# A change to a kernel

A Trainium2 kernel in raw Bass. Each change is traced through the code before it is run; then its result is given, and at the end why.

## The inputs

From the reference program:

~~~python
kernel_name = 'mk_gps_d1_gnn_r8_7e26f8'
~~~

The reference program's inputs, by name, type and shape:

~~~text
x: float32 [6250, 256]
src: int32 [206250]
dst: int32 [206250]
L0_gnn_W: float32 [256, 256]
L0_gnn_attn_l: float32 [1, 8, 32]
L0_gnn_attn_r: float32 [1, 8, 32]
L0_gnn_bias: float32 [256]
L0_mix_W_qkv: float32 [256, 768]
L0_mix_b_qkv: float32 [768]
L0_mix_W_out: float32 [256, 256]
L0_mix_b_out: float32 [256]
L0_ffn_Wr: float32 [256, 8]
L0_ffn_br: float32 [8]
L0_ffn_W1: float32 [8, 256, 512]
L0_ffn_b1: float32 [8, 512]
L0_ffn_W2: float32 [8, 512, 256]
L0_ffn_b2: float32 [8, 256]
L0_ffn_gamma: float32 [256]
L0_ffn_beta: float32 [256]
~~~

## The kernel

This version passes the check below. Parts that the changes do not touch are left out, as marked.

~~~python
import math
from contextlib import ExitStack
import concourse.bass as bass
from concourse import mybir
F32 = mybir.dt.float32
BF16 = mybir.dt.bfloat16
I32 = mybir.dt.int32
ALU = mybir.AluOpType
ACT = mybir.ActivationFunctionType
AX = mybir.AxisListType
RMAX = bass.bass_isa.ReduceOp.max
P = 128
N = 6250
C = 256
H = 8
HC = C // H
KC = C // P
NT = -(-N // P)
LAST = N - (NT - 1) * P
E = 206250
G = 2
EG = G * P
U = -(-E // EG)
STEPS = U + NT - 1
SB = 4
LAG = 2
HS = SB // 2
MB = [3, 4]
TB = SB * G
NB = -(-STEPS // SB)
A1 = 8
R3 = 3
IT = NB // R3
KCH = -(-(NB * SB + SB) // P)
KS = KCH * P
UCH = -(-U // P)
UF = U // P
ROW = 448
ROWS = [4, 5, 6, 7][-(KS // ROW):]
NONE = 16384
TW = C + H
PARTS = 3
AW = 2 * H
NE = 8
F = 512
FC = F // P
TOP = 2
CAPACITY = float(math.ceil(N * 1.25 / NE))
SLOPE = 0.2
LN_EPS = 1e-5
EPS_DIV = 1e-7
EPS_NORM = 1e-12
TINY = 1e-30
SPREAD = 40.0
BIG = 1e30
XP = 7
NXP = NT // XP
XH = 4 * XP
XD = NT - 10
FG = 3
HB = [2, 3, 7, 2, 3, 7, 2, 3]
HB_BEFORE = [-1, 0, -2] + [f - 2 for f in range(3, len(HB))]
NG = NT // FG
A2_LAST = NT - 1
KV = A2_LAST + 1
B_FIRST = KV + 1
B_LAST = B_FIRST + (NT - 1) // R3
assert NB == IT * R3 + 1 and NT == FG * NG + 1 and (NT - 1) % R3 == 0 and (NT - 1) % A1 == 0 and B_LAST < IT
assert (R3 * SB) % len(MB) == 0 and KS % ROW == 0
def wait(eng, sem, count):
    if isinstance(count, int) and count <= 0:
        return
    eng.wait_ge(sem, count)
class Chain:
    def __init__(self, eng, sem, base=0):
        self.eng, self.sem, self.n = eng, sem, base
    def __call__(self, ins):
        ins.then_inc(self.sem, 1)
        self.n = self.n + 1
        self.eng.wait_ge(self.sem, self.n)
def build(nc, x, src, dst, W, attn_l, attn_r, gnn_bias, W_qkv, b_qkv, W_out, b_out,
          Wr, br, W1, b1, W2, b2, gamma, beta, out):
    h_tab = nc.dram_tensor("h_tab", [NT * P, TW], F32).ap()
    xx_d = nc.dram_tensor("xx_d", [NT, P, 2 * C], F32).ap()
    xn_d, xnt_d = xx_d[:, :, 0:C], xx_d[:, :, C:2 * C]
    dst_d = nc.dram_tensor("dst_d", [KS, EG], BF16).ap()
    q2t_d = nc.dram_tensor("q2t_d", [NT, P, C], F32).ap()
    with ExitStack() as ctx:
        def sb(name, shape, dt=F32):
            return ctx.enter_context(nc.sbuf_tensor(name, shape, dt))
        def sem(name):
            return ctx.enter_context(nc.semaphore(name))
        def sems(name, n):
            return [sem(f"{name}{i}") for i in range(n)]
        bank = [ctx.enter_context(nc.psum_tensor(f"bank{i}", [P, 512], F32)) for i in range(8)]
        X = sb("X", [P, NT, C])
        acc = sb("acc", [P, NT * TW])
        WORK = R3 * TB * (TW + P + P // 2)
        work = sb("work", [P, WORK])
# ... lines 100 to 109 left out
        zs = sb("zs", [P, TB, AW])
# ... lines 111 to 113 left out
        ones = sb("ones", [P, P])
# ... lines 115 to 125 left out
        stat = sb("stat", [P, NT, 6])
        sc = sb("sc", [P, 4, NT])
        nq = sb("nq", [P, NT])
        mean = sb("mean", [P, NT])
        rstd = sb("rstd", [P, NT])
# ... lines 131 to 135 left out
        sq = sb("sq", [P, C])
        qs = sb("qs", [P, 8])
        small = sb("small", [P, 32])
# ... lines 139 to 143 left out
        mcol = sb("mcol", [P, KC])
        route = sb("route", [1, 16, NE])
        route_i = sb("route_i", [1, TOP], I32)
# ... lines 147 to 150 left out
        RW = TB * TW
# ... lines 152 to 167 left out
        def view(n):
            nonlocal o
            o += n
            return work[:, o - n:o]
# ... lines 172 to 190 left out
        A_COLS = A1 * (2 * C + C + 2 * H)
        o = 0
        def early(n):
            nonlocal o
            o += n
            return acc[:, o - n:o]
# ... lines 197 to 202 left out
        w1_sb = view(TOP * KC * F).rearrange("p (e k f) -> p e k f", e=TOP, k=KC)
        w2_sb = view(TOP * FC * C).rearrange("p (e f d) -> p e f d", e=TOP, f=FC)
        b1_sb = view(TOP * FC).rearrange("p (e f) -> p e f", e=TOP)
# ... lines 206 to 212 left out
        ystat = view(2 * FG * 6).rearrange("p (a t s) -> p a t s", a=2, s=6)
        ysc = view(2 * 6 * FG).rearrange("p (a s t) -> p a s t", a=2, s=6)
        assert o <= WORK, (o, WORK)
        def acc_tile(t):
            return acc[:, t * TW:(t + 1) * TW]
        var_ready = sem("var_ready")
        root_ready = sem("root_ready")
# ... lines 220 to 226 left out
        dve_own = sem("dve_own")
# ... lines 228 to 274 left out
        hotT_ready = sem("hotT_ready")
        dst_squared = sem("dst_squared")
# ... lines 277 to 305 left out
        msg_scaled = sem("msg_scaled")
        x1_made = sem("x1_made")
        x2_late = sem("x2_late")
        x2_scaled = sem("x2_scaled")
        x2_ready = sem("x2_ready")
        mean_made = sem("mean_made")
        mean_kept = sem("mean_kept")
        logits_made = sem("logits_made")
        soft_in = sem("soft_in")
        soft_out = sem("soft_out")
        route_ready = sem("route_ready")
        w1_loaded = sem("w1_loaded")
        e_loaded = sem("e_loaded")
# ... lines 319 to 334 left out
        XC = (NT - 1) // 6
        NX1, NX = 2 * TOP, 2 * TOP + 2
        NWG, NW = 3, 9
        LN = [(g * A1, g * A1 + A1) for g in range(NT // A1)] + [(NT - 1, NT)]
        LN_AT = [g * A1 + 5 for g in range(NT // A1)]
        TT = 3
        T_CONVERT = 30
        T_TURN = T_CONVERT + 3
        def phases(eng, batch):
            def three(i, side, first=False):
                for q in range(R3):
                    batch(i, q, side, first)
            three(0, "qk")
            with eng.Fori(1, A2_LAST) as i:
                three(i, "qk")
            three(A2_LAST, "qk")
            three(KV, "kv")
            three(B_FIRST, "mix", True)
            with eng.Fori(B_FIRST + 1, B_LAST) as i:
                three(i, "mix")
            three(B_LAST, "mix_end")
            with eng.Fori(B_LAST + 1, IT) as i:
                three(i, "")
            batch(IT, 0, "", False)
        def first_pass(tile):
            for t in range(NT):
                tile(t, t % A1, t // A1)
        def table_chunks(t):
            n = t - T_TURN
            return range(KCH * n // TT, KCH * (n + 1) // TT) if 0 <= n < TT else ()
        def all_stored(eng, sems_):
            for p in range(A1):
                eng.wait_ge(sems_[p], 16 * ((NT - 1 - p) // A1 + 1))
        @block.sync
        def _(sp):
            HX = XC // 2
# ... lines 371 to 381 left out
            def tile(t, p, n):
                sp.wait_ge(xnt_kept, t + 1)
                sp.dma_start(xx_d[t:t + 1].rearrange("o p c -> p (o c)"), xx_a[p]).then_inc(xx_stored[p], 16)
                sp.wait_ge(h_kept, t + 1)
                sp.dma_start(h_tab[t * P:(t + 1) * P, :], h_a[p][:, 0:TW]).then_inc(h_stored[p], 16)
                if t == T_CONVERT + 2:
                    sp.wait_ge(dst_kept, 1)
                    sp.dma_start(dst_d.rearrange("(c p) e -> p c e", p=P), b_dst).then_inc(dst_stored, 16)
            first_pass(tile)
            all_stored(sp, xx_stored)
            def load_dst(b, q):
                sp.dma_start(hotT[q].rearrange("p j e -> p (j e)"),
                             dst_d[bass.ds(b * SB, SB)].rearrange("s e -> (s e)").unsqueeze(0).to_broadcast([P, SB * EG])
                             ).then_inc(dst_in[q], 16)
# ... lines 396 to 401 left out
            def store_q2t(t):
                sp.wait_ge(q2t_kept, t + 1)
                sp.dma_start(q2t_d[bass.ds(t, 1)].rearrange("o p c -> p (o c)"),
                             q2t_c[:].rearrange("p k n -> p (k n)")).then_inc(q2t_stored, 16)
            def batch(i, q, side, first):
# ... lines 407 to 410 left out
                if side == "qk" and q == 0:
                    wait(sp, qk_made, i)
                    sp.dma_start(xnt_c[:].rearrange("p k n -> p (k n)"),
                                 xnt_d[bass.ds(i, 1)].rearrange("o p c -> p (o c)")).then_inc(xnt_loaded, 16)
                    wait(sp, kx_added, i)
                    sp.sem_inc(load_begun, 1)
                    sp.dma_start(xn_c[:, 0:C], xn_d[bass.ds(i, 1)].rearrange("o p c -> p (o c)")).then_inc(xn_loaded, 16)
                    if not (isinstance(i, int) and i == 0):
                        store_q2t(i - 1)
                if side == "kv" and q == 0:
                    store_q2t(NT - 1)
                if side == "mix" or (side == "mix_end" and q == 0):
# ... lines 423 to 426 left out
                    wait(sp, mix_made, t - R3 + 1)
                    sp.dma_start(mix_in[q][0], xnt_d[bass.ds(t, 1)].rearrange("o p c -> p (o c)")).then_inc(mix_loaded[q], 16)
                    sp.dma_start(mix_in[q][1], q2t_d[bass.ds(t, 1)].rearrange("o p c -> p (o c)")).then_inc(mix_loaded[q], 16)
            phases(sp, batch)
            for q in range(R3):
                sp.wait_ge(dst_in[q], 16 * (IT + 1))
            sp.wait_ge(x2_ready, 1)
            sp.dma_start(gb[:, 0, :], gamma.unsqueeze(0).to_broadcast([P, C])).then_inc(e_loaded, 16)
            sp.dma_start(gb[:, 1, :], beta.unsqueeze(0).to_broadcast([P, C])).then_inc(e_loaded, 16)
            sp.wait_ge(route_ready, 1)
            which = [sp.value_load(route_i[0:1, e:e + 1], min_val=0, max_val=NE - 1) for e in range(TOP)]
            for e, n in enumerate(which):
                sp.dma_start(w1_sb[:, e], W1[bass.ds(n, 1)].rearrange("o (k p) f -> p (o k) f", p=P)).then_inc(w1_loaded, 16)
                sp.dma_start(b1_sb[:, e, :], b1[bass.ds(n, 1)].rearrange("o (f p) -> p (o f)", p=P),
                             allow_slow_non_contiguous=True).then_inc(w1_loaded, 16)
            for e, n in enumerate(which):
                sp.dma_start(b2r[:, e, :], b2[bass.ds(n, 1)]).then_inc(e_loaded, 16)
                sp.dma_start(w2_sb[:, e], W2[bass.ds(n, 1)].rearrange("o (f p) d -> p (o f) d", p=P)).then_inc(e_loaded, 16)
            def store(g, p):
                sp.wait_ge(y_ready, g + 1)
                if isinstance(g, int) and g == NG:
                    sp.dma_start(out[g * FG * P:N, :], y[p][0:LAST, 0, :]).then_inc(out_stored[p], 16)
                    return
                sp.dma_start(out[bass.ds(g * FG * P, FG * P), :].rearrange("(t p) c -> p t c", p=P),
                             y[p][:, :, :]).then_inc(out_stored[p], 16)
# ... lines 452 to 454 left out
            store(NG, 0)
            sp.wait_ge(out_stored[0], 16 * (NG // 2 + 1))
            sp.wait_ge(out_stored[1], 16 * (NG // 2))
        @block.gpsimd
        def _(pool):
            nc.gpsimd.memset(ident[:], 0.0).then_inc(id_set, 1)
            nc.gpsimd.memset(ones[:], 1.0).then_inc(id_set, 1)
            pool.wait_ge(id_set, 1)
            nc.gpsimd.affine_select(out=ident[:], in_=ident[:], compare_op=ALU.not_equal, fill=1.0, base=0,
                                    pattern=[[-1, P]], channel_multiplier=1).then_inc(id_set, 1)
# ... lines 465 to 469 left out
            w4 = wqkv[:, :, 0:2 * C].rearrange("p k (a n) -> p k a n", a=2)
            pool.wait_ge(w_summed, 2)
            link(pl.tensor_scalar(small[:, 8:12], small[:, 0:4], -1.0 / C, None, ALU.mult))
            link(pl.tensor_scalar(small[0:1, 12:14], small[0:1, 4:6], -1.0 / C, None, ALU.mult))
# ... lines 474 to 479 left out
            pool.sem_inc(wqk_ready, 1)
            pool.wait_ge(ucol_ready, 1)
            for c in range(KCH):
                for g, table in ((g_src, src), (g_dst, dst)):
                    nc.gpsimd.indirect_dma_start(
                        out=g[:, c, :], out_offset=None, in_=table,
                        in_offset=bass.IndirectOffsetOnAxis(ap=ucol_i[:, c:c + 1], axis=0)).then_inc(steps_gathered, 16)
            pool.wait_ge(ext_ready, 1)
            nc.gpsimd.partition_all_reduce(amax[:, 1, :], amax[:, 0, :], P, RMAX).then_inc(ext_all, 1)
            all_stored(pool, h_stored)
            pool.wait_ge(dst_stored, 16)
            def batch(i, q, side, first):
                b = i * R3 + q
                pool.wait_ge(idx_ready, b + 1)
                for j in range(TB):
                    if j % G == 0:
                        wait(pool, summed, SB * (b - R3) + j // G + 1)
                        pool.sem_inc(step_begun, 1)
                    nc.gpsimd.indirect_dma_start(
                        out=ring[q][:, j, :], out_offset=None, in_=h_tab,
                        in_offset=bass.IndirectOffsetOnAxis(ap=idx[:, q, j:j + 1], axis=0)).then_inc(gathered[q], 16)
                if isinstance(i, int) and i == 0 and q == R3 - 1:
                    pool.wait_ge(flag_ready, 1)
                    wide = pool.value_load(flag[0:1, 0:1], min_val=0, max_val=1)
                    with pool.If(wide > 0):
                        seg_gathers()
            def seg_gathers():
                with pool.Fori(0, NB * TB) as j:
                    pool.wait_ge(seg_hot, j + 1)
                    nc.gpsimd.tensor_copy(seg_i[:], srcT[:, bass.ds(j, 1)]).then_inc(seg_idx, 1)
                    pool.wait_ge(seg_idx, j + 1)
                    pool.sem_inc(seg_begun, 1)
                    nc.gpsimd.indirect_dma_start(
                        out=seg_rows, out_offset=None, in_=h_tab,
                        in_offset=bass.IndirectOffsetOnAxis(ap=seg_i[:, 0:1], axis=0)).then_inc(seg_in, 16)
                pool.wait_ge(seg_hot, NB * TB + 1)
            phases(pool, batch)
            def stage(g, p, n):
                wait(pool, x2_turned, g - 1)
                a3 = acc[:].rearrange("p (t w) -> p t w", w=TW)
                nc.gpsimd.tensor_copy(x2s[p][:, 0:n, :], a3[:, bass.ds(g * FG, n), 0:C]).then_inc(x2_staged, 1)
            pool.wait_ge(x2_ready, XD)
            pool.wait_ge(x2_late, NT - XD)
            stage(0, 0, FG)
            stage(1, 1, FG)
            with pool.Fori(1, NG // 2) as i:
                stage(i * 2, 0, FG)
                stage(i * 2 + 1, 1, FG)
            stage(NG, 0, 1)
        @block.scalar
        def _(act):
# ... lines 531 to 543 left out
            ):
                act.dma_start(dst_ap, src_ap).then_inc(loaded, 16)
            def root(n, r):
                act.wait_ge(var_ready, n + 1)
                nc.scalar.activation(r, r, ACT.Sqrt).then_inc(root_ready, 1)
            act.wait_ge(lastd_clear, 1)
            nc.scalar.copy(acc[:, A_COLS:], small[:, 31:32].to_broadcast([P, NT * TW - A_COLS])).then_inc(acc_zero, 1)
            def turned_xn(t, p, n):
                act.wait_ge(xn_turned, t + 1)
                wait(act, h_made, t - A1 + 1)
                wait(act, xx_stored[p], n * 16)
                nc.scalar.copy(xnt_a[p].rearrange("p k n -> p (k n)"), bank[p % 2][:, 0:C]).then_inc(xnt_kept, 1)
            def tile(t, p, n):
                if t + 1 < NT:
# ... lines 558 to 560 left out
                wait(act, a_kept, t - A1 + 1)
                nc.scalar.copy(h_a[p], bank[2 + p % 2][:, 0:C + 2 * H]).then_inc(h_kept, 1)
                if t in LN_AT:
                    g = LN_AT.index(t) + 1
# ... lines 565 to 576 left out
            def index(b, q):
                nc.scalar.copy(idx[:, q, :], srcT[:, bass.ds(b * TB, TB)]).then_inc(idx_ready, 1)
            def transposed(b, q, n):
                act.wait_ge(dst_in[q], n * 16)
                nc.scalar.activation(hotT[q], hotT[q], ACT.Square, bias=pcol[:]).then_inc(dst_squared, 1)
                act.wait_ge(dst_squared, b + 1)
                nc.scalar.activation(hotT[q], hotT[q], ACT.Relu, bias=ones[:, 0:1], scale=-1.0).then_inc(hotT_ready, 1)
            def weights(b, q):
                act.wait_ge(u_ready, b + 1)
                u = zb[:, q, 0, :].rearrange("p (j h) -> p j h", h=H)
                nc.scalar.activation(pk_ex, u, ACT.Exp).then_inc(ex_ready, 1)
                nc.scalar.activation(ring[q][:, :, C:TW], u, ACT.Exp).then_inc(den_ready, 1)
# ... lines 589 to 591 left out
            act.wait_ge(dst_stored, 16)
            nc.scalar.copy(wvT.rearrange("p k n -> p (k n)"), bank[5][:]).then_inc(wvt_kept, 1)
            for stored in (h_stored, xx_stored):
                all_stored(act, stored)
            act.wait_ge(a_kept, NT)
            act.wait_ge(acc_zero, 1)
            nc.scalar.copy(acc[:, 0:A_COLS], acc[:, A_COLS:2 * A_COLS]).then_inc(acc_zero, 1)
            transposed(0, 0, 1)
            transposed(1, 1, 1)
            weights(0, 0)
            def batch(i, q, side, first):
# ... lines 603 to 609 left out
                if side == "qk":
                    if q == 1:
                        act.wait_ge(qk_made, i + 1)
                        wait(act, q2_turned, i)
                        nc.scalar.activation(q2[:], bank[5][:, 0:C], ACT.Square, accum_out=qs[:, 0:1]).then_inc(q2_squared, 1)
                        nc.scalar.activation(k2[:], bank[5][:, C:2 * C], ACT.Square, accum_out=qs[:, 1:2]).then_inc(q2_squared, 1)
                    if q == 2:
                        act.wait_ge(k2_ready, i + 1)
                        nc.scalar.activation(sq[:], q2[:], ACT.Square, accum_out=nq[:, bass.ds(i, 1)]).then_inc(k2_squared, 1)
                        act.wait_ge(k2_squared, i * 2 + 1)
                        nc.scalar.activation(sq[:], k2[:], ACT.Square).then_inc(k2_squared, 1)
                if (side == "qk" and q == 0 and not (isinstance(i, int) and i == 0)):
                    keep_q2t(i - 1)
                if side == "kv" and q == 0:
                    keep_q2t(NT - 1)
                    act.wait_ge(k2_squared, 2 * NT)
                    nc.scalar.activation(nq[:], nq[:], ACT.Sqrt).then_inc(roots, 1)
                    act.wait_ge(kx_kept, 1)
                    nc.scalar.activation(small[:, 16:16 + KC], kx[:, :, C + 1], ACT.Sqrt).then_inc(roots, 1)
                if side == "kv" and q == 1:
                    act.wait_ge(kx_turned, 1)
                    nc.scalar.copy(wqkv[:].rearrange("p k n -> p (k n)")[:, 0:2 * C], bank[5][:]).then_inc(kxt_kept, 1)
            def keep_q2t(t):
                act.wait_ge(q2_turned, t + 1)
                wait(act, q2t_stored, 16 * t)
                nc.scalar.copy(q2t_c[:].rearrange("p k n -> p (k n)"), bank[5][:, 0:C]).then_inc(q2t_kept, 1)
            phases(act, batch)
            for n, (a, e, e_act) in enumerate(((0, XH, XH), (XH, NT, XD))):
                root(len(LN) + n, rstd[:, a:e])
                act.wait_ge(x2_scaled, n + 1)
                for t in range(a, e_act):
                    nc.scalar.activation(acc_tile(t)[:, 0:C], X[:, t, :], ACT.Identity, bias=sc[:, 3, t:t + 1],
                                         scale=rstd[:, t:t + 1]).then_inc(x2_ready, 1)
            act.wait_ge(mean_made, 1)
            nc.scalar.copy(sq[0:1, :], bank[0][0:1, 0:C]).then_inc(mean_kept, 1)
            act.wait_ge(mean_made, 2)
            nc.scalar.copy(mcol[:], bank[1][:, 16:16 + KC]).then_inc(mean_kept, 1)
            act.wait_ge(soft_in, 1)
            nc.scalar.activation(route[:, 2, :], route[:, 1, :], ACT.Exp).then_inc(soft_out, 1)
            act.wait_ge(soft_in, 2)
            nc.scalar.activation(route[:, 6, :], route[:, 5, :], ACT.Exp).then_inc(soft_out, 1)
            act.wait_ge(soft_in, 3)
            nc.scalar.activation(route[:, 12, 0:1], route[:, 11, 0:1], ACT.Exp).then_inc(soft_out, 1)
            def x2_out(g, p, n):
                act.wait_ge(x2_turned, g + 1)
                for k in range(KC):
                    nc.scalar.copy(x2t[p][:, k, 0:n * P], bank[k][:, 0:n * P]).then_inc(x2t_kept, 1)
            def hidden(g, p, n, roots=True):
                for f in range(TOP * FC):
                    if f == FC and roots:
                        root(g + len(LN), ysc[:, p, 5, :])
                    act.wait_ge(hid_made, g * (TOP * FC) + f + 1)
                    nc.scalar.activation(hT[p][:, f, 0:n * P], bank[HB[f]][:, 0:n * P], ACT.Gelu,
                                         bias=b1_sb[:, f // FC, f % FC:f % FC + 1]).then_inc(hid_kept, 1)
            x2_out(0, 0, FG)
            act.wait_ge(w1_loaded, 16 * NX1)
            hidden(0, 0, FG, False)
            x2_out(1, 1, FG)
# ... lines 668 to 671 left out
                    hidden(i * 2 + p, p, FG)
            x2_out(NG, 0, 1)
            hidden(NG, 0, 1)
            root(NG + len(LN) + 1, ysc[:, 1, 5, :])
            root(NG + len(LN) + 2, ysc[:, 0, 5, 0:1])
        @block.tensor
        def _(pe):
            mm = nc.tensor.matmul
# ... lines 680 to 682 left out
            def xn_in(t, p):
                pe.wait_ge(xn_ready, t + 1)
                wait(pe, xnt_kept, t - 1)
                for k in range(KC):
                    ins = turn(bank[p % 2][:, k * P:(k + 1) * P], xn_a[p][:, k * P:(k + 1) * P], ident[:])
                ins.then_inc(xn_turned, 1)
# ... lines 689 to 736 left out
            def pick(b, q):
                _, ts = nc.values_load_multi_w_load_instructions(
                    t_a2c[0:1, bass.ds(b * SB, SB)], engines=[mybir.EngineType.PE], min_val=0,
                    max_val=(NT - 1) * PARTS * AW, skip_runtime_bounds_check_because="steps' node tiles are clamped")
                pe.wait_ge(hotT_ready, b + 1)
                wait(pe, u_ready, b)
                for j in range(TB):
                    ins = mm(bank[2][:, j * PARTS * AW:(j + 1) * PARTS * AW], hotT[q][:, j, :],
                             a2p[:, bass.ds(ts[j // G], PARTS * AW)], start=True, stop=True)
                ins.then_inc(a2c_picked, 1)
# ... lines 747 to 831 left out
            def x2_in(g, p, n):
                pe.wait_ge(x2_staged, g + 1)
                wait(pe, x2t_kept, g * KC)
                for k in range(KC):
                    for j in range(n):
                        ins = turn(bank[k][:, j * P:(j + 1) * P], x2s[p][:, j, k * P:(k + 1) * P], ident[:])
                ins.then_inc(x2_turned, 1)
            by_act, by_dve = list(range(XH, XD)), list(range(XD, NT))
            order = list(range(XH))
            for k in range(max(len(by_act), len(by_dve))):
                order += by_act[k:k + 1] + by_dve[k:k + 1]
            for k, t in enumerate(order):
                n = LAST if t == NT - 1 else P
                if t < XD:
                    pe.wait_ge(x2_ready, t + 1)
                else:
                    pe.wait_ge(x2_late, t - XD + 1)
                ins = mm(bank[0][0:1, 0:C], ones[0:n, 0:1], acc_tile(t)[0:n, 0:C], start=(k == 0), stop=(k == NT - 1))
            ins.then_inc(mean_made, 1)
            pe.wait_ge(mean_kept, 1)
            for k in range(KC):
                ins = mm(bank[1][:, 16 + k:17 + k], sq[0:1, k * P:(k + 1) * P], ones[0:1, 0:1], start=True, stop=True)
            ins.then_inc(mean_made, 1)
            pe.wait_ge(mean_kept, 2)
            for k in range(KC):
                ins = mm(bank[1][0:1, 0:NE], mcol[:, k:k + 1], wr_sb[:, k, :], start=(k == 0), stop=(k == KC - 1))
            ins.then_inc(logits_made, 1)
            pe.wait_ge(soft_in, 1)
            x2_in(0, 0, FG)
            pe.wait_ge(route_ready, 1)
            mm(bank[4][:, 0:TOP], ones[0:1, :], route[0:1, 14, 0:TOP], start=True, stop=True).then_inc(wsel_made, 1)
            def hidden(g, p, n):
                pe.wait_ge(x2t_kept, (g + 1) * KC)
                for f in range(TOP * FC):
                    before = HB_BEFORE[f]
                    wait(pe, hid_kept, g * (TOP * FC) + before)
                    for k in range(KC):
                        ins = mm(bank[HB[f]][:, 0:n * P], w1_sb[:, f // FC, k, (f % FC) * P:(f % FC + 1) * P],
                                 x2t[p][:, k, 0:n * P], start=(k == 0), stop=(k == KC - 1))
                    ins.then_inc(hid_made, 1)
            def down(g, p, n):
                pe.wait_ge(hid_kept, (g + 1) * (TOP * FC))
                for j in range(n):
                    wait(pe, y_added, g * FG + j - FG + 1)
                    for f in range(TOP * FC):
                        ins = mm(bank[4 + j][:, 0:C], hT[p][:, f, j * P:(j + 1) * P], w2_sb[:, f // FC, f % FC, :],
                                 start=(f == 0), stop=(f == TOP * FC - 1))
                    ins.then_inc(y_made, 1)
            pe.wait_ge(w1_loaded, 16 * NX1)
            hidden(0, 0, FG)
            x2_in(1, 1, FG)
            pe.wait_ge(b2_ready, 1)
            mm(bank[6][:, 0:C], ones[0:1, :], b2r[0:1, 2, :], start=True, stop=True).then_inc(b2_made, 1)
            pe.wait_ge(w2_scaled, 1)
            for g in range(2):
# ... lines 887 to 901 left out
        def _(dve):
            v = nc.vector
            own = Chain(dve, dve_own)
            def ln_var(link, st, s, m, r):
                v.tensor_tensor(s[1], st[:, :, 2], st[:, :, 5], ALU.add).then_inc(link.sem, 1)
                v.tensor_tensor(s[2], st[:, :, 1], st[:, :, 4], ALU.add).then_inc(link.sem, 1)
                link.n = link.n + 2
                link(v.tensor_tensor(s[0], st[:, :, 1], st[:, :, 4], ALU.subtract))
                link(v.scalar_tensor_tensor(out=s[0], in0=s[0], scalar=C / 4.0, in1=s[0], op0=ALU.mult, op1=ALU.mult))
                v.tensor_scalar(m, s[2], 0.5, None, ALU.mult).then_inc(link.sem, 1)
                link.n = link.n + 1
                link(v.tensor_tensor(s[1], s[1], s[0], ALU.add))
                v.tensor_scalar(r, s[1], 1.0 / C, LN_EPS, ALU.mult, ALU.add).then_inc(var_ready, 1)
            def ln_root(link, n, r):
                dve.wait_ge(root_ready, n + 1)
                link(v.reciprocal(r, r))
            def ln_stats(link, n, st, s, m, r):
                ln_var(link, st, s, m, r)
                ln_root(link, n, r)
# ... lines 921 to 935 left out
            def measure(t):
                v.bn_stats(stat[:, t, :], X[:, t, :]).then_inc(x_measured, 1)
            def ln_of(g):
                a, e = LN[g]
                return stat[:, a:e, :], [sc[:, n, a:e] for n in range(4)], mean[:, a:e], rstd[:, a:e]
# ... lines 941 to 966 left out
            def pasts():
                dve.wait_ge(tiles_counted, 1)
                own(v.tensor_tensor(first[0:NT], bank[7][0:NT, 480:481], ucol[0:NT, 0:1], ALU.add))
                v.tensor_scalar(past[0:NT, :], kio[0:NT, :], first[0:NT], None, ALU.is_ge).then_inc(past_ready, 1)
# ... lines 971 to 1016 left out
            def keep(t, p):
                dve.wait_ge(h_kept, t + 1)
                v.tensor_copy(a2c[:, t * AW:(t + 1) * AW], h_a[p][:, C:C + AW]).then_inc(a_kept, 1)
            def convert():
                dve.wait_ge(steps_gathered, 16 * 2 * KCH)
                v.tensor_copy(f_src.rearrange("p c e -> p (c e)"), g_src.rearrange("p c e -> p (c e)")).then_inc(f_ready, 1)
                for c in range(KCH):
                    ins = v.tensor_scalar(f_dst[:, c, :], g_dst[:, c, :], tcol[:, c:c + 1], None, ALU.subtract)
                ins.then_inc(f_ready, 1)
                dve.wait_ge(f_ready, 2)
                v.tensor_copy(b_dst.rearrange("p c e -> p (c e)"), f_dst.rearrange("p c e -> p (c e)")).then_inc(dst_kept, 1)
# ... lines 1028 to 1037 left out
            def one_hots(b, q):
                wait(dve, summed, (b - R3 + 1) * SB)
                v.tensor_tensor(hot[q], iota_b.unsqueeze(1).to_broadcast([P, TB, P]),
                                dstT[:, bass.ds(b * TB, TB)].unsqueeze(2).to_broadcast([P, TB, P]),
                                ALU.is_equal).then_inc(hot_ready, 1)
# ... lines 1043 to 1106 left out
            def exponents(b, q, n):
                dve.wait_ge(gathered[q], n * 16 * TB)
                dve.wait_ge(a2c_picked, b + 1)
                z = [zb[:, q, k, :].rearrange("p (j h) -> p j h", h=H) for k in range(3)]
                pk = bank[2][:, 0:TB * PARTS * AW].rearrange("p (j k a) -> p j a k", k=PARTS, a=AW)
                link = Chain(dve, z_own, b * 4)
                link(v.tensor_reduce(zs[:], pk, AX.X, ALU.add))
                link(v.tensor_tensor(z[0], ring[q][:, :, C:TW], zs[:, :, H:AW], ALU.add))
                link(v.scalar_tensor_tensor(out=z[1], in0=z[0], scalar=SLOPE, in1=z[0], op0=ALU.mult, op1=ALU.max))
                link(v.tensor_tensor(z[2], z[1], zs[:, :, 0:H], ALU.subtract))
                v.tensor_scalar(z[0], z[2], 0.0, None, ALU.min).then_inc(u_ready, 1)
# ... lines 1118 to 1126 left out
                def scale(k):
                    m = ring[q][:, k * 4:k * 4 + 4, 0:C].rearrange("p j (h c) -> p j h c", h=H)
                    ex = pk_ex[:, k * 4:k * 4 + 4, :].unsqueeze(3).to_broadcast([P, 4, H, HC])
                    v.tensor_tensor(m, m, ex, ALU.mult).then_inc(msg_ready, 1)
                def add(s):
                    n = b * SB + s
                    dve.wait_ge(summed, n + 1)
                    wait(dve, added, n)
                    a = acc[:, bass.ds(ts[s + before], TW)]
                    v.tensor_tensor(a, bank[MB[(q * SB + s) % len(MB)]][:, 0:TW], a, ALU.add).then_inc(added, 1)
# ... lines 1137 to 1186 left out
            for n in range(NB * SB - LAG, NB * SB):
# ... lines 1188 to 1190 left out
                a = acc[:, bass.ds(t, TW)]
                v.tensor_tensor(a, bank[MB[n % len(MB)]][:, 0:TW], a, ALU.add).then_inc(added, 1)
            a3 = acc[:].rearrange("p (t w) -> p t w", w=TW)
            dve.wait_ge(added, NB * SB)
            den = a3[:, :, C:TW]
            own(v.tensor_scalar(a1t[:], den, TINY, None, ALU.max))
            own(v.reciprocal(a1t[:], a1t[:]))
            dve.wait_ge(mix_added, 2 * NT)
            for c in range(NXP + 2):
                if c < NXP:
                    m = a3[:, c * XP:(c + 1) * XP, 0:C].rearrange("p t (h c) -> p t h c", h=H)
                    r_ = a1t[:, c * XP:(c + 1) * XP, :].unsqueeze(3).to_broadcast([P, XP, H, HC])
                    v.tensor_tensor(m, m, r_, ALU.mult).then_inc(msg_scaled, 1)
                if 0 < c <= NXP:
                    dve.wait_ge(msg_scaled, c)
                    xc = X[:, (c - 1) * XP:c * XP, :]
                    v.tensor_tensor(xc, xc, a3[:, (c - 1) * XP:c * XP, 0:C], ALU.add).then_inc(x1_made, 1)
                if c > 1:
                    dve.wait_ge(x1_made, c - 1)
                    for t in range((c - 2) * XP, (c - 1) * XP):
                        ins = v.bn_stats(stat[:, t, :], X[:, t, :])
                    own(ins)
                for n, (a, e) in enumerate(((0, XH), (XH, NT))):
                    if e == (c - 1) * XP:
                        ln_stats(own, len(LN) + n, stat[:, a:e, :], [sc[:, k, a:e] for k in range(4)], mean[:, a:e], rstd[:, a:e])
                        own(v.scalar_tensor_tensor(out=sc[:, 3, a:e], in0=mean[:, a:e], scalar=-1.0, in1=rstd[:, a:e],
                                                   op0=ALU.mult, op1=ALU.mult))
                        dve.sem_inc(x2_scaled, 1)
            for t in range(XD, NT):
                v.tensor_scalar(acc_tile(t)[:, 0:C], X[:, t, :], mean[:, t:t + 1], rstd[:, t:t + 1],
                                ALU.subtract, ALU.mult).then_inc(x2_late, 1)
            def r(n, w=NE):
                return route[0:1, n, 0:w]
            io = iota_p[0:1, 0:NE]
# ... lines 1225 to 1249 left out
                if e == 0:
                    own(v.tensor_scalar(r(10), io, route[0:1, 13, e:e + 1], 4.0, ALU.is_equal, ALU.mult))
                    own(v.tensor_tensor(r(7), r(7), r(10), ALU.subtract))
            own(v.tensor_tensor(r(11, 1), r(9, 1), r(8, 1), ALU.subtract))
            dve.sem_inc(soft_in, 1)
            own(v.tensor_copy(route_i[0:1, 0:TOP], route[0:1, 13, 0:TOP]))
            dve.wait_ge(soft_out, 3)
            own(v.tensor_scalar(r(15, 1), r(12, 1), 1.0, None, ALU.add))
            own(v.reciprocal(route[0:1, 14, 0:1], r(15, 1)))
            own(v.tensor_tensor(route[0:1, 14, 1:2], route[0:1, 14, 0:1], r(12, 1), ALU.mult))
            dve.sem_inc(route_ready, 1)
            dve.wait_ge(wsel_made, 1)
            own(v.tensor_copy(wsel[:], bank[4][:, 0:TOP]))
            dve.wait_ge(e_loaded, 16 * NX)
            own(v.tensor_scalar(b2r[:, 2, :], b2r[:, 0, :], wsel[0:1, 0:1], None, ALU.mult))
# ... lines 1265 to 1273 left out
            def finish(g, p, n):
# ... lines 1275 to 1277 left out
                for j in range(n):
                    dve.wait_ge(y_made, g * FG + j + 1)
                    v.tensor_tensor(y[p][:, j, :], bank[4 + j][:, 0:C],
                                    acc[:, bass.ds((g * FG + j) * TW, C)], ALU.add).then_inc(y_added, 1)
                dve.wait_ge(y_added, g * FG + n)
                yy = y[p][:, 0:n, :]
                def wide(a):
                    return a.unsqueeze(1).to_broadcast([P, n, C])
                link(v.tensor_tensor(yy, yy, wide(b2w), ALU.add))
                for j in range(n):
                    ins = v.bn_stats(ystat[:, p, j, :], y[p][:, j, :])
                link(ins)
                ln_stats(link, len(LN) + 2 + g, ystat[:, p, 0:n, :], [ysc[:, p, k, 0:n] for k in range(4)], ysc[:, p, 4, 0:n], ysc[:, p, 5, 0:n])
                for j in range(n):
                    ins = v.tensor_scalar(y[p][:, j, :], y[p][:, j, :], ysc[:, p, 4, j:j + 1], ysc[:, p, 5, j:j + 1],
                                          ALU.subtract, ALU.mult)
                link(ins)
                link(v.tensor_tensor(yy, yy, wide(gb[:, 0, :]), ALU.mult))
                link(v.tensor_tensor(yy, yy, wide(gb[:, 1, :]), ALU.add))
                v.tensor_tensor(yy, yy, X[:, bass.ds(g * FG, n), :], ALU.add).then_inc(y_ready, 1)
            n_links = 12
            finish(0, 0, FG)
# ... lines 1300 to 1304 left out
_IN = ['x', 'src', 'dst', 'L0_gnn_W', 'L0_gnn_attn_l', 'L0_gnn_attn_r', 'L0_gnn_bias', 'L0_mix_W_qkv', 'L0_mix_b_qkv',
       'L0_mix_W_out', 'L0_mix_b_out', 'L0_ffn_Wr', 'L0_ffn_br', 'L0_ffn_W1', 'L0_ffn_b1', 'L0_ffn_W2', 'L0_ffn_b2',
       'L0_ffn_gamma', 'L0_ffn_beta']
def kernel(**inputs):
# ... lines 1309 to 1313 left out
    for name in _IN:
# ... lines 1315 to 1320 left out
        args.append(nc.dram_tensor(name, a.shape, mybir.dt.from_np(a.dtype), kind="ExternalInput").ap())
    args.append(nc.dram_tensor("out", (N, C), F32, kind="ExternalOutput").ap())
# ... lines 1323 to 1326 left out
~~~

## The check

Each version is built for the chip and then run in the instruction-level simulator with its race detector on. The run must end, and the outputs must be finite and agree with the reference within bounds. A version can fail by a data race, a semaphore race, a deadlock, NaN or inf, wrong values, a read of memory that it has not written, or a refusal by the build. The simulator fills memory that was never written with NaN and refuses most reads of bytes that still belong to an earlier tile.

## Change 1, to the kernel above

~~~diff
--- before.py
+++ after.py
@@ -55,8 +55,9 @@
 BIG = 1e30
 XP = 7
 NXP = NT // XP
-XH = 4 * XP
-XD = NT - 10
+XG = [4 * XP, 6 * XP, NT]
+XA = 2
+XD = 18
 FG = 3
 HB = [2, 3, 7, 2, 3, 7, 2, 3]
 HB_BEFORE = [-1, 0, -2] + [f - 2 for f in range(3, len(HB))]
@@ -213,6 +214,7 @@
         ystat = view(2 * FG * 6).rearrange("p (a t s) -> p a t s", a=2, s=6)
         ysc = view(2 * 6 * FG).rearrange("p (a s t) -> p a s t", a=2, s=6)
         assert o <= WORK, (o, WORK)
+        nmr = zs[:].rearrange("p j a -> p (j a)")[:, 0:NT]
         def acc_tile(t):
             return acc[:, t * TW:(t + 1) * TW]
         var_ready = sem("var_ready")
@@ -306,10 +308,13 @@
         msg_scaled = sem("msg_scaled")
         x1_made = sem("x1_made")
         x2_late = sem("x2_late")
+        x1_summed = sem("x1_summed")
         x2_scaled = sem("x2_scaled")
         x2_ready = sem("x2_ready")
+        rm_summed = sem("rm_summed")
         mean_made = sem("mean_made")
         mean_kept = sem("mean_kept")
+        chosen = sem("chosen")
         logits_made = sem("logits_made")
         soft_in = sem("soft_in")
         soft_out = sem("soft_out")
@@ -430,15 +435,15 @@
             phases(sp, batch)
             for q in range(R3):
                 sp.wait_ge(dst_in[q], 16 * (IT + 1))
-            sp.wait_ge(x2_ready, 1)
+            sp.wait_ge(x1_made, 1)
             sp.dma_start(gb[:, 0, :], gamma.unsqueeze(0).to_broadcast([P, C])).then_inc(e_loaded, 16)
             sp.dma_start(gb[:, 1, :], beta.unsqueeze(0).to_broadcast([P, C])).then_inc(e_loaded, 16)
-            sp.wait_ge(route_ready, 1)
-            which = [sp.value_load(route_i[0:1, e:e + 1], min_val=0, max_val=NE - 1) for e in range(TOP)]
-            for e, n in enumerate(which):
-                sp.dma_start(w1_sb[:, e], W1[bass.ds(n, 1)].rearrange("o (k p) f -> p (o k) f", p=P)).then_inc(w1_loaded, 16)
-                sp.dma_start(b1_sb[:, e, :], b1[bass.ds(n, 1)].rearrange("o (f p) -> p (o f)", p=P),
-                             allow_slow_non_contiguous=True).then_inc(w1_loaded, 16)
+            sp.wait_ge(chosen, 1)
+            which = [sp.value_load(route_i[0:1, 0:1], min_val=0, max_val=NE - 1)]
+            sp.dma_start(w1_sb[:, 0], W1[bass.ds(which[0], 1)].rearrange("o (k p) f -> p (o k) f", p=P)).then_inc(w1_loaded, 16)
+            sp.dma_start(b1_sb[:, 0, :], b1[bass.ds(which[0], 1)].rearrange("o (f p) -> p (o f)", p=P),
+                         allow_slow_non_contiguous=True).then_inc(w1_loaded, 16)
+            which.append(sp.value_load(route_i[0:1, 1:2], min_val=0, max_val=NE - 1))
             for e, n in enumerate(which):
                 sp.dma_start(b2r[:, e, :], b2[bass.ds(n, 1)]).then_inc(e_loaded, 16)
                 sp.dma_start(w2_sb[:, e], W2[bass.ds(n, 1)].rearrange("o (f p) d -> p (o f) d", p=P)).then_inc(e_loaded, 16)
@@ -518,10 +523,11 @@
                 wait(pool, x2_turned, g - 1)
                 a3 = acc[:].rearrange("p (t w) -> p t w", w=TW)
                 nc.gpsimd.tensor_copy(x2s[p][:, 0:n, :], a3[:, bass.ds(g * FG, n), 0:C]).then_inc(x2_staged, 1)
+            pool.wait_ge(x2_ready, 2 * FG)
+            stage(0, 0, FG)
+            stage(1, 1, FG)
             pool.wait_ge(x2_ready, XD)
             pool.wait_ge(x2_late, NT - XD)
-            stage(0, 0, FG)
-            stage(1, 1, FG)
             with pool.Fori(1, NG // 2) as i:
                 stage(i * 2, 0, FG)
                 stage(i * 2 + 1, 1, FG)
@@ -634,22 +640,44 @@
                 wait(act, q2t_stored, 16 * t)
                 nc.scalar.copy(q2t_c[:].rearrange("p k n -> p (k n)"), bank[5][:, 0:C]).then_inc(q2t_kept, 1)
             phases(act, batch)
-            for n, (a, e, e_act) in enumerate(((0, XH, XH), (XH, NT, XD))):
-                root(len(LN) + n, rstd[:, a:e])
-                act.wait_ge(x2_scaled, n + 1)
-                for t in range(a, e_act):
-                    nc.scalar.activation(acc_tile(t)[:, 0:C], X[:, t, :], ACT.Identity, bias=sc[:, 3, t:t + 1],
+            def sums(c):
+                act.wait_ge(x1_made, c + 1)
+                for t in range((c + 1) * XP - XA, (c + 1) * XP):
+                    nc.scalar.activation(sq[:], X[:, t, :], ACT.Identity, scale=-1.0 / C,
+                                         accum_out=sc[:, 3, t:t + 1]).then_inc(x1_summed, 1)
+                    act.wait_ge(x1_summed, 2 * ((c + 1) * XA - (c + 1) * XP + t) + 1)
+                    nc.scalar.activation(sq[:], X[:, t, :], ACT.Square, bias=sc[:, 3, t:t + 1],
+                                         accum_out=sc[:, 2, t:t + 1]).then_inc(x1_summed, 1)
+            def normal(a, e):
+                for t in range(a, e):
+                    nc.scalar.activation(acc_tile(t)[:, 0:C], X[:, t, :], ACT.Identity, bias=nmr[:, t:t + 1],
                                          scale=rstd[:, t:t + 1]).then_inc(x2_ready, 1)
-            act.wait_ge(mean_made, 1)
-            nc.scalar.copy(sq[0:1, :], bank[0][0:1, 0:C]).then_inc(mean_kept, 1)
-            act.wait_ge(mean_made, 2)
-            nc.scalar.copy(mcol[:], bank[1][:, 16:16 + KC]).then_inc(mean_kept, 1)
+            x2_root = len(LN)
+            for c in range(4):
+                sums(c)
+            root(x2_root, rstd[:, 0:XG[0]])
+            sums(4)
+            act.wait_ge(x2_scaled, 1)
+            normal(0, 6)
+            sums(5)
+            root(x2_root + 1, rstd[:, XG[0]:XG[1]])
+            normal(6, 12)
+            sums(6)
+            root(x2_root + 2, rstd[:, XG[1]:XG[2]])
+            nc.scalar.activation(small[0:1, 30:31], small[0:1, 31:32], ACT.Exp)
+            normal(12, XD)
             act.wait_ge(soft_in, 1)
             nc.scalar.activation(route[:, 2, :], route[:, 1, :], ACT.Exp).then_inc(soft_out, 1)
             act.wait_ge(soft_in, 2)
             nc.scalar.activation(route[:, 6, :], route[:, 5, :], ACT.Exp).then_inc(soft_out, 1)
             act.wait_ge(soft_in, 3)
             nc.scalar.activation(route[:, 12, 0:1], route[:, 11, 0:1], ACT.Exp).then_inc(soft_out, 1)
+            act.wait_ge(chosen, 1)
+            second = act.value_load(route_i[0:1, 1:2], min_val=0, max_val=NE - 1)
+            act.dma_start(w1_sb[:, 1], W1[bass.ds(second, 1)].rearrange("o (k p) f -> p (o k) f", p=P)).then_inc(w1_loaded, 16)
+            act.dma_start(b1_sb[:, 1, :], b1[bass.ds(second, 1)].rearrange("o (f p) -> p (o f)", p=P),
+                          allow_slow_non_contiguous=True).then_inc(w1_loaded, 16)
+            nc.scalar.activation(small[0:1, 30:31], small[0:1, 31:32], ACT.Gelu)
             def x2_out(g, p, n):
                 act.wait_ge(x2_turned, g + 1)
                 for k in range(KC):
@@ -657,7 +685,7 @@
             def hidden(g, p, n, roots=True):
                 for f in range(TOP * FC):
                     if f == FC and roots:
-                        root(g + len(LN), ysc[:, p, 5, :])
+                        root(g + len(LN) + 1, ysc[:, p, 5, :])
                     act.wait_ge(hid_made, g * (TOP * FC) + f + 1)
                     nc.scalar.activation(hT[p][:, f, 0:n * P], bank[HB[f]][:, 0:n * P], ACT.Gelu,
                                          bias=b1_sb[:, f // FC, f % FC:f % FC + 1]).then_inc(hid_kept, 1)
@@ -672,8 +700,8 @@
                     hidden(i * 2 + p, p, FG)
             x2_out(NG, 0, 1)
             hidden(NG, 0, 1)
-            root(NG + len(LN) + 1, ysc[:, 1, 5, :])
-            root(NG + len(LN) + 2, ysc[:, 0, 5, 0:1])
+            root(NG + len(LN) + 2, ysc[:, 1, 5, :])
+            root(NG + len(LN) + 3, ysc[:, 0, 5, 0:1])
         @block.tensor
         def _(pe):
             mm = nc.tensor.matmul
@@ -836,21 +864,16 @@
                     for j in range(n):
                         ins = turn(bank[k][:, j * P:(j + 1) * P], x2s[p][:, j, k * P:(k + 1) * P], ident[:])
                 ins.then_inc(x2_turned, 1)
-            by_act, by_dve = list(range(XH, XD)), list(range(XD, NT))
-            order = list(range(XH))
-            for k in range(max(len(by_act), len(by_dve))):
-                order += by_act[k:k + 1] + by_dve[k:k + 1]
-            for k, t in enumerate(order):
+            for t in range(NT):
                 n = LAST if t == NT - 1 else P
-                if t < XD:
-                    pe.wait_ge(x2_ready, t + 1)
-                else:
-                    pe.wait_ge(x2_late, t - XD + 1)
-                ins = mm(bank[0][0:1, 0:C], ones[0:n, 0:1], acc_tile(t)[0:n, 0:C], start=(k == 0), stop=(k == NT - 1))
-            ins.then_inc(mean_made, 1)
-            pe.wait_ge(mean_kept, 1)
-            for k in range(KC):
-                ins = mm(bank[1][:, 16 + k:17 + k], sq[0:1, k * P:(k + 1) * P], ones[0:1, 0:1], start=True, stop=True)
+                if t == 0 or t in XG:
+                    pe.wait_ge(x2_scaled, 1 + (XG.index(t) + 1 if t else 0))
+                for k, o_ in enumerate((0, 2)):
+                    mm(bank[o_][:, 0:1], X[0:n, t, k * P:(k + 1) * P], rstd[0:n, t:t + 1], start=(t == 0), stop=False,
+                       skip_group_check=True)
+            pe.wait_ge(rm_summed, 1)
+            for k, o_ in enumerate((0, 2)):
+                ins = mm(bank[o_][:, 0:1], ones[:], small[:, 29:30], start=False, stop=True, skip_group_check=True)
             ins.then_inc(mean_made, 1)
             pe.wait_ge(mean_kept, 2)
             for k in range(KC):
@@ -1196,6 +1219,30 @@
             own(v.tensor_scalar(a1t[:], den, TINY, None, ALU.max))
             own(v.reciprocal(a1t[:], a1t[:]))
             dve.wait_ge(mix_added, 2 * NT)
+            def x2_stats(g):
+                a, e = ([0] + XG)[g], XG[g]
+                dve.wait_ge(x1_summed, 2 * XA * (e // XP))
+                st, s_ = stat[:, a:e, :], [sc[:, k, a:e] for k in range(3)]
+                lo = stat[:, a:e, :].rearrange("p (c t) s -> p c t s", t=XP)
+                v.tensor_tensor(sc[:, 1, a:e], st[:, :, 2], st[:, :, 5], ALU.add).then_inc(dve_own, 1)
+                v.tensor_tensor(nq[:, a:e], st[:, :, 1], st[:, :, 4], ALU.add).then_inc(dve_own, 1)
+                own.n += 2
+                own(v.tensor_tensor(sc[:, 0, a:e], st[:, :, 1], st[:, :, 4], ALU.subtract))
+                own(v.scalar_tensor_tensor(out=sc[:, 0, a:e], in0=sc[:, 0, a:e], scalar=C / 4.0, in1=sc[:, 0, a:e],
+                                           op0=ALU.mult, op1=ALU.mult))
+                v.tensor_scalar(mean[:, a:e], nq[:, a:e], 0.5, None, ALU.mult).then_inc(dve_own, 1)
+                own.n += 1
+                own(v.tensor_tensor(sc[:, 1, a:e], sc[:, 1, a:e], sc[:, 0, a:e], ALU.add))
+                def by_act(x):
+                    return x.rearrange("p (c t) -> p c t", t=XP)[:, :, XP - XA:XP]
+                v.tensor_copy(by_act(sc[:, 1, a:e]), by_act(sc[:, 2, a:e])).then_inc(dve_own, 1)
+                own.n += 1
+                own(v.tensor_scalar(by_act(mean[:, a:e]), by_act(sc[:, 3, a:e]), -1.0, None, ALU.mult))
+                v.tensor_scalar(rstd[:, a:e], sc[:, 1, a:e], 1.0 / C, LN_EPS, ALU.mult, ALU.add).then_inc(var_ready, 1)
+                ln_root(own, len(LN) + g, rstd[:, a:e])
+                own(v.scalar_tensor_tensor(out=nmr[:, a:e], in0=mean[:, a:e], scalar=-1.0, in1=rstd[:, a:e],
+                                           op0=ALU.mult, op1=ALU.mult))
+                dve.sem_inc(x2_scaled, 1)
             for c in range(NXP + 2):
                 if c < NXP:
                     m = a3[:, c * XP:(c + 1) * XP, 0:C].rearrange("p t (h c) -> p t h c", h=H)
@@ -1207,18 +1254,16 @@
                     v.tensor_tensor(xc, xc, a3[:, (c - 1) * XP:c * XP, 0:C], ALU.add).then_inc(x1_made, 1)
                 if c > 1:
                     dve.wait_ge(x1_made, c - 1)
-                    for t in range((c - 2) * XP, (c - 1) * XP):
+                    for t in range((c - 2) * XP, (c - 1) * XP - XA):
                         ins = v.bn_stats(stat[:, t, :], X[:, t, :])
                     own(ins)
-                for n, (a, e) in enumerate(((0, XH), (XH, NT))):
-                    if e == (c - 1) * XP:
-                        ln_stats(own, len(LN) + n, stat[:, a:e, :], [sc[:, k, a:e] for k in range(4)], mean[:, a:e], rstd[:, a:e])
-                        own(v.scalar_tensor_tensor(out=sc[:, 3, a:e], in0=mean[:, a:e], scalar=-1.0, in1=rstd[:, a:e],
-                                                   op0=ALU.mult, op1=ALU.mult))
-                        dve.sem_inc(x2_scaled, 1)
-            for t in range(XD, NT):
-                v.tensor_scalar(acc_tile(t)[:, 0:C], X[:, t, :], mean[:, t:t + 1], rstd[:, t:t + 1],
-                                ALU.subtract, ALU.mult).then_inc(x2_late, 1)
+                if (c - 1) * XP in XG:
+                    x2_stats(XG.index((c - 1) * XP))
+            own(v.tensor_reduce(small[:, 29:30], nmr[:], AX.X, ALU.add))
+            dve.sem_inc(rm_summed, 1)
+            dve.wait_ge(mean_made, 1)
+            v.tensor_copy(mcol[:, 0:1], bank[0][:, 0:1]).then_inc(mean_kept, 1)
+            v.tensor_copy(mcol[:, 1:2], bank[2][:, 0:1]).then_inc(mean_kept, 1)
             def r(n, w=NE):
                 return route[0:1, n, 0:w]
             io = iota_p[0:1, 0:NE]
@@ -1250,14 +1295,18 @@
                 if e == 0:
                     own(v.tensor_scalar(r(10), io, route[0:1, 13, e:e + 1], 4.0, ALU.is_equal, ALU.mult))
                     own(v.tensor_tensor(r(7), r(7), r(10), ALU.subtract))
+            own(v.tensor_copy(route_i[0:1, 0:TOP], route[0:1, 13, 0:TOP]))
+            dve.sem_inc(chosen, 1)
             own(v.tensor_tensor(r(11, 1), r(9, 1), r(8, 1), ALU.subtract))
             dve.sem_inc(soft_in, 1)
-            own(v.tensor_copy(route_i[0:1, 0:TOP], route[0:1, 13, 0:TOP]))
             dve.wait_ge(soft_out, 3)
             own(v.tensor_scalar(r(15, 1), r(12, 1), 1.0, None, ALU.add))
             own(v.reciprocal(route[0:1, 14, 0:1], r(15, 1)))
             own(v.tensor_tensor(route[0:1, 14, 1:2], route[0:1, 14, 0:1], r(12, 1), ALU.mult))
             dve.sem_inc(route_ready, 1)
+            for t in range(XD, NT):
+                v.tensor_scalar(acc_tile(t)[:, 0:C], X[:, t, :], mean[:, t:t + 1], rstd[:, t:t + 1],
+                                ALU.subtract, ALU.mult).then_inc(x2_late, 1)
             dve.wait_ge(wsel_made, 1)
             own(v.tensor_copy(wsel[:], bank[4][:, 0:TOP]))
             dve.wait_ge(e_loaded, 16 * NX)
@@ -1287,7 +1336,7 @@
                 for j in range(n):
                     ins = v.bn_stats(ystat[:, p, j, :], y[p][:, j, :])
                 link(ins)
-                ln_stats(link, len(LN) + 2 + g, ystat[:, p, 0:n, :], [ysc[:, p, k, 0:n] for k in range(4)], ysc[:, p, 4, 0:n], ysc[:, p, 5, 0:n])
+                ln_stats(link, len(LN) + 3 + g, ystat[:, p, 0:n, :], [ysc[:, p, k, 0:n] for k in range(4)], ysc[:, p, 4, 0:n], ysc[:, p, 5, 0:n])
                 for j in range(n):
                     ins = v.tensor_scalar(y[p][:, j, :], y[p][:, j, :], ysc[:, p, 4, j:j + 1], ysc[:, p, 5, j:j + 1],
                                           ALU.subtract, ALU.mult)
~~~

### Trace

**Step 1. The diff, in order.**
- Constants: `XH` goes. `XG = [28, 42, 49]`, `XA = 2`, `XD = 18` (was 39), with NT = 49, XP = 7, LAST = 106.
- `nmr` is a 49-column view of `zs`, which has 8·16 = 128.
- New semaphores: `x1_summed`, `rm_summed`, `chosen`.
- Sync: `gb` loads wait for `x1_made`. Expert 0's `w1_sb`, `b1_sb` load after `chosen`.
- Pool: stages 0 and 1 start at `x2_ready` 6.
- Scalar: `sums`, `normal`, three roots, dummy Exp and Gelu, expert 1's loads, root indices up by one.
- Tensor: the node mean becomes X times `rstd` in banks 0 and 2.
- Vector: `x2_stats`, bn_stats on five tiles of seven, `mcol` copies, earlier `route_i`, later `x2_late`, `finish` index up by one.

**Step 2. Do Scalar and Vector block each other?** Vector makes `x1_made` 1..7 in trips c = 1..7. `(c - 1) * XP in XG` holds at c = 5, 7, 8. At c = 5 `x2_stats(0)` waits `x1_summed` 2·2·4 = 16; Scalar reaches 16 from `sums(0..3)`, which need `x1_made` 4, while five are made. Vector then raises `var_ready`, Scalar's first root answers, and `x2_scaled` becomes 1.

`sums(4)` needs 5 and has it. `sums(5)` needs 6, from c = 6. At c = 7 the wait is 24, met by six calls; root 1 answers. `normal(6, 12)` needs only group 0. `sums(6)` needs 7, made at c = 7 before the statistics. At c = 8 the wait is 28 and seven calls give 28. No cycle here.

**Step 3. Root numbering.** len(LN) = 7, so the groups use 7, 8, 9 and `finish(g)` uses 10 + g. `hidden(g)` serves finish g−2, hence 8 + g, which is `g + len(LN) + 1`. The final two are NG + 9 for NG−1 and NG + 10 for NG. All agree.

**Step 4. Statistics.** Scalar's Identity with scale −1/C accumulates −mean in `sc[:, 3]`. The wait is 2·(2(c+1) − 7(c+1) + t) + 1: for c = 0, t = 5 it is 1, for t = 6 it is 3, for c = 6, t = 48 it is 27. Each is the count after the Identity just issued, so the bias is complete. Square with that bias accumulates C·var in `sc[:, 2]`.

Vector builds C·var in `sc[:, 1]` for every tile, then overwrites the last two of each seven. Those two tiles' `stat` entries are left from the first pass, and their results are replaced before `rstd`. The write of `mean` is counted by `own.n += 1`, and the next `own` waits for that count before `by_act(mean)` is overwritten. The `sc[:, 1]` copy likewise precedes a full `own` wait. Values and local orders close.

**Step 5. Does `sq` race with itself?** Square(t) writes `sq`, then Identity(t+1) writes `sq` with no wait between. The earlier `q == 2` code has `act.wait_ge(k2_squared, i * 2 + 1)` between two writes of `sq`, so the question is real. No engine reads the new contents of `sq`; only the accumulators are used, in separate columns. The Trainium skill's PSUM page calls the ScalarE queue strict FIFO; its ScalarE page says neighbouring activations overlap by about 93 ns. Both writers use one engine, one address range and one order of elements. No wrong value can follow, but the printed lines have no semaphore here. It stays as a residual risk of a race report.

**Step 6. The mean on Tensor.** Waits at t = 0, 28, 42 are `x2_scaled` 1, 2, 3, covering the `rstd` groups. X[0:n, t, 128 columns] gives K = n, M = 128; `rstd` gives one column. Start is set once in bank 0 and once in bank 2, so each accumulation keeps its own bank. The final matmul of `ones` with `small[:, 29:30]` adds the sum of −mean·rstd on all channels. `rm_summed` follows the completed reduction over all 49 `nmr` columns.

Rows 106..127 of tile 48 are excluded from the first term but included in this one. If those X rows are zero, their mean and `nmr` are zero. With biases they add at most a common offset to the channel sums, from 22 rows of 6250. The padding's contents lie in left-out lines; no material error is shown.

`mean_made` 1 follows both banks' last writes. Vector copies banks 0 and 2 to the two `mcol` columns, and Tensor waits `mean_kept` 2 before reading them. `x2_in(0)` overwrites banks 0 and 1 only after `soft_in` 1, and hidden uses bank 2 later. These close.

**Step 7. `acc` and staging.** `normal(0, 6)` follows `x2_scaled` 1, after Vector has read chunks 0..3. Stages 0 and 1 read tiles 0..5, covered by `x2_ready` 6. Later stages wait for 18 and for `x2_late` 31. Vector issues those 31 writes before `wsel_made`, so no circle arises: `wsel` needs only `route_ready` and Tensor's stage 0 turn.

**Step 8. Expert loads.** `route_i` is completed by `own` before `chosen`. Sync adds two increments of 16 to `w1_loaded`, Scalar two: 64 equals 16·NX1. The waiters demand the full total, so the mixture of queues cannot satisfy them early. `e_loaded` is still 2 + 4 = 6 transfers. Scalar waits `chosen` after `soft_in` 3, and Vector raises `chosen` before that third increment.

**Step 9. The earlier `gb` write.** `x1_made` 1 follows `added` NB·SB and `mix_added` 2·NT, so consumed ring and message data are finished. Sync separately waits for all `dst_in` loads. Scalar's trailing work was formerly implied by `x2_ready`; whether it reaches past the last batch into bytes under `gb` depends on left-out layout and batch lines. No overlap is shown.

**Step 10. Small additions.** The dummy Exp and Gelu both write `small[0:1, 30:31]`, with three `soft_out` activations between them; column 31 is the input already used as zero. `nmr` replaces `zs` after Vector's last exponent use, on that same engine. `small[:, 29:30]` is written before Tensor reads it.

**Step 11. Weighing.** Counts, values and new handoffs agree. The remaining doubts are the unread `sq` rewrites and the earlier `gb` load over unseen layout. The riskiest new cross-engine access is Tensor's read of `rstd`, closed by `pe.wait_ge(x2_scaled, ...)`. The forecast is a pass, with a data race as the chief alternative.

Verdict before the run: it passes the check (chance of passing: 66 in 100).

### Result

The version failed with a data race.

~~~text
RaceCondition: Single-core race (core 0)
WRITE(work) without proper synchronization with prior op WRITE(work) which is Activation instruction #1456, but this WRITE is only synchronized with Activation instructions through #1454. The current op is SDMA packets on HWDGE queue of SP (qSPDynamicHW) engines 0,1,2,3,4,5,6,7,8,9,10,11,12,13,14,15 (#570 on engine 0).
Prior Instruction I-2590 : ACT Activation wait:S[dst_squared]>=R[Activation_tmp_2576] out=[dt.bfloat16@work_set+19840:[[21888, 128], [1, 1024]]] in=[dt.bfloat16@work_set+19840:[[21888, 128], [1, 1024]], dt.float32@ones_set:[[128, 128], [1, 1]], -1, 0] func=ActivationFunctionType.Relu  update:S[hotT_ready]++1
Current Instruction I-534 :  SP DMACopy wait:S[x1_made]>=1 out=[dt.float32@work_set+10248:[[10944, 128], [1, 256]]] in=[dt.float32@L0_ffn_gamma_set:[[0, 128], [1, 256]]] queue=qSPDynamicHW mode=Copy oob_is_err=True cce_op=AluOpType.bypass single_packet=False ant_dge_precooked=True  update:S[e_loaded]+=16
Prior Instruction Traceback:
  File
~~~

## Trying a fix

Step 9 named this doubt: `x1_made` covers Vector, not Scalar's trailing `hotT` Relu (#1456), which overlaps the `gamma` load at `work` 10248. `x1_summed` 1 follows that Relu and restores the order; it also lets step 5's unordered `sq` rewrites wait for each earlier Square.

~~~diff
--- before.py
+++ after.py
@@ -436,5 +436,5 @@
             for q in range(R3):
                 sp.wait_ge(dst_in[q], 16 * (IT + 1))
-            sp.wait_ge(x1_made, 1)
+            sp.wait_ge(x1_summed, 1)
             sp.dma_start(gb[:, 0, :], gamma.unsqueeze(0).to_broadcast([P, C])).then_inc(e_loaded, 16)
             sp.dma_start(gb[:, 1, :], beta.unsqueeze(0).to_broadcast([P, C])).then_inc(e_loaded, 16)
@@ -644,4 +644,5 @@
                 act.wait_ge(x1_made, c + 1)
                 for t in range((c + 1) * XP - XA, (c + 1) * XP):
+                    wait(act, x1_summed, 2 * ((c + 1) * XA - (c + 1) * XP + t))
                     nc.scalar.activation(sq[:], X[:, t, :], ACT.Identity, scale=-1.0 / C,
                                          accum_out=sc[:, 3, t:t + 1]).then_inc(x1_summed, 1)
~~~

The first Identity of `sums(0)` waits for `x1_made` 1 and is issued after all batches, so its increment orders both engines' earlier work before the `gb` loads. Nothing in `sums(0)` needs Sync, so no circle arises. The added waits count 0, 2, 4 up to 26, always increments already issued. A second race in the earlier staging or expert loads, or a value error from padding, may still be hidden; a pass is the likelier outcome. Chance of passing: 79 in 100.

The patched version passed the check.

The run confirms that the gamma load races no longer with the Relu; it did not test the new wait inside `sums` alone, so that hunk is not proven necessary, and the patched version was not run on a chip. The patch cures the fault. It gives up the start of the `gb` loads at `x1_made` 1: they now follow Scalar's first Identity in `sums(0)`. Sync could instead wait for the last Relu's own `hotT_ready` count; most of the calls that set this count are in left-out lines.

## Why change 1 failed

A DMA may reuse scratch only after every last reader and writer of those bytes, and an increment vouches only for the engine work it comes behind. The old `x2_ready` was raised behind `phases(act, batch)` on Scalar's in-order queue. On a chip the order is equally missing, and the Trainium skill's architecture page calls unsynchronised access to the same memory a real hazard: a late Relu would overwrite gamma. How often it is late was not run.

The trace in hindsight. Step 9 stood at the fault and let it go. It noted that Sync "waits for all `dst_in` loads" and rightly named Scalar's trailing work, but it left that work to the unprinted lines and ended on "No overlap is shown". Step 11's "new handoffs agree" was therefore false for this one. A finished load is not a finished slot: the printed `transposed` waits for `dst_in` and then writes `hotT[q]` twice, with Square and with Relu. `dst_in` ends at IT + 1 on three slots, which makes NB + 2 loads for NB batches, so late transposes could have no reader. The `dst_in` waits just before the load hinted that `gb` lies over `hotT`.

Step 5's doubt about `sq` was not the reported pair, and whether the checker would object was not run separately. The patched version puts a wait for the earlier Square before each Identity in `sums` but the first, whose count of 0 makes `wait` return at once. With these contents of `sq` unread, ScalarE's strict FIFO leaves no harm shown on a chip.

To carry over. When a wait on one engine's semaphore is swapped for another's so that a DMA can reuse scratch earlier, list every last reader and writer of those bytes, including prefetched work that nobody consumes. A wait for the load does not cover an in-place pass that follows it.
